# A change to a kernel

A Trainium2 kernel in raw Bass. Each change is traced through the code before it is run; then its result is given, and at the end why.

## The inputs

From the reference program:

~~~python
kernel_name = 'mk_seq_postln_d1_jaxref_r8_39df27'
_drawn_inputs = setup_inputs
def setup_inputs(seed: int=0):
    np.random.seed(seed)
    _w = jnp.asarray
    def _L0_attn_setup():
        import jax, jax.numpy as jnp
        import numpy as np
        D_MODEL = 128
        NUM_HEADS = 16
        D_K = D_MODEL // NUM_HEADS
        ROPE_THETA = 10000.0
        def _apply_rope(t):
            S, dk = (t.shape[-2], t.shape[-1])
            inv_freq = 1.0 / ROPE_THETA ** (jnp.arange(0, dk, 2) / dk)
            angles = jnp.outer(jnp.arange(S), inv_freq)
            cos = jnp.repeat(jnp.cos(angles), 2, axis=-1).astype(t.dtype)
            sin = jnp.repeat(jnp.sin(angles), 2, axis=-1).astype(t.dtype)
            t_even = t[..., 0::2]
            t_odd = t[..., 1::2]
            t_rot = jnp.stack([-t_odd, t_even], axis=-1).reshape(t.shape)
            return t * cos + t_rot * sin
        key = jax.random.key(seed)
        kx, kq, kk, kv, ko = jax.random.split(key, 5)
        B, S = (4, 256)
        std = (2.0 / (D_MODEL + D_MODEL)) ** 0.5
        def w(k):
            return jax.random.truncated_normal(k, -3.0, 3.0, (D_MODEL, D_MODEL), jnp.float32) * std
        return {'x': jax.random.normal(kx, (B, S, D_MODEL), jnp.float32), 'Wq': w(kq), 'Wk': w(kk), 'Wv': w(kv), 'Wo': w(ko)}
    _L0_attn_in = _L0_attn_setup()
    def _L0_ffn_setup():
        import jax, jax.numpy as jnp
        import numpy as np
        B, S, H, E, F = (2, 256, 128, 8, 512)
        key = jax.random.key(seed)
        k1, k2, k3, k4 = jax.random.split(key, 4)
        h = jax.random.normal(k1, (B, S, H), dtype=jnp.float32)
        Wr = jax.random.normal(k2, (H, E), dtype=jnp.float32) / np.sqrt(H)
        W1 = jax.random.normal(k3, (E, H, F), dtype=jnp.float32) / np.sqrt(H)
        W2 = jax.random.normal(k4, (E, F, H), dtype=jnp.float32) / np.sqrt(F)
        return {'h': h, 'Wr': Wr, 'W1': W1, 'W2': W2}
    _L0_ffn_in = _L0_ffn_setup()
    _d = {'L0_attn_x': _L0_attn_in['x'], 'L0_attn_Wq': _L0_attn_in['Wq'], 'L0_attn_Wk': _L0_attn_in['Wk'], 'L0_attn_Wv': _L0_attn_in['Wv'], 'L0_attn_Wo': _L0_attn_in['Wo'], 'L0_ffn_Wr': _L0_ffn_in['Wr'], 'L0_ffn_W1': _L0_ffn_in['W1'], 'L0_ffn_W2': _L0_ffn_in['W2']}
    _x0 = _d['L0_attn_x']
    _d['L0_attn_x'] = jax.random.normal(jax.random.fold_in(jax.random.key(seed), 1), (4, 1024, 128), dtype=_x0.dtype)
    del _x0
    return _d
def setup_inputs(seed=0):
    import zlib
    import numpy as np
    out = dict(_drawn_inputs(seed))
    spreads = {}
    factors = {}
    for name, (base, spread) in spreads.items():
        noise = np.random.default_rng([zlib.crc32(name.encode()), seed]).standard_normal(out[name].shape)
        drawn = base * np.exp(spread * noise) if base else spread * noise
        out[name] = jnp.asarray(drawn.astype(out[name].dtype))
    for name, factor in factors.items():
        out[name] = (out[name] * factor).astype(out[name].dtype)
    return out
~~~

## The kernel

This version passes the check below. Parts that the changes do not touch are left out, as marked.

~~~python
from contextlib import ExitStack
import numpy as np
import concourse.bass as bass
from concourse import mybir
F32 = mybir.dt.float32
BF16 = mybir.dt.bfloat16
U32 = mybir.dt.uint32
F32R = mybir.dt.float32r
ALU = mybir.AluOpType
ACT = mybir.ActivationFunctionType
AX = mybir.AxisListType
P = 128
D = 128
H = 16
DK = D // H
G = 4
NG = H // G
NEG = -3.0e38
EPS = 1e-5
# ... lines 20 to 26 left out
def score_items():
    out = []
    for half in range(2):
        for j in range(4 * half + 4):
            w = 512 - max(0, P * j - 512 * half)
# ... lines 32 to 42 stand in the diff
NE, NM = len(E_ITEMS), len(M_ITEMS)
M_HALF = sum(1 for m in M_ITEMS if m[0] == 0)
E_HALF = sum(1 for e in E_ITEMS if e[0] == 0)
DIAGONAL = [j >= 4 * half for half, j, _ in E_ITEMS]
PV_GROUPS = sorted({(half, j) for half, j, _ in E_ITEMS})
PV_LAST = [max(n for n, e in enumerate(E_ITEMS) if e[:2] == g) for g in PV_GROUPS]
GROUP_OF = [PV_GROUPS.index(e[:2]) for e in E_ITEMS]
PV_PARTS = [1 if j == 0 else GROUP_OF.count(n) for n, (_, j) in enumerate(PV_GROUPS)]
NPV = len(PV_GROUPS)
IN_SLOT = ("E", "M", "MT", "N", "P", "AT", "O", "XT", "LG", "CT", "D")
LEAD = 7
# ... lines 54 to 59 stand in the diff
def maxima_of(db, g):
    items = [("M", db, g, m) for m in range(NM)]
    return items[:M_HALF + 2] + [("MT", db, g, 0)] + items[M_HALF + 2:]
def frame(db, g, maxima, extra, start=0, stop=NE, late=0):
    e_work = [0 if e < start + late else (512 - max(0, P * j - 512 * half)) * len(heads)
# ... lines 65 to 67 left out
    steps, n = [], 0
# ... lines 69 to 76 left out
def output_steps(db, g, first):
    before = {} if first else {2: [("C", *unit_before(db, g), 1)], 4: [("N", *unit_before(db, g), 1)]}
# ... lines 79 to 81 left out
        before[1] = [("MT", db, g, 1)]
# ... lines 83 to 88 left out
        for e, steps in plan.items():
# ... lines 90 to 97 left out
def ending(db):
    one = lambda kind, m=0: (kind, db, 0, m)
    choice = [one("R", i) for i in range(CHOICE_STEPS)]
    rank = [one("K", i) for i in range(RANK_STEPS)]
# ... lines 102 to 107 left out
def laid(*units):
    return [("V", 1, g, 0) for g in units]
def numbered(steps, pad=True):
    out, n = [], 0
    if pad:
        steps = steps + [("D", 0, 0, i) for i in range(-sum(x[0] in IN_SLOT for x in steps) % SLOTS)]
    for step in steps:
        out.append((*step, n))
        n += step[0] in IN_SLOT
    return out, n
def units_2_3(last):
    if last:
        weights = {5: [("W2", 0, 0, 0)]}
        table = [("B", 0, 0, m) for m in range(TABLE_STEPS)]
        first_tiles = {2: table[:8], 3: table[8:16], 5: table[16:24], 6: table[24:],
                       9: [("BT", 0, 0, 0)] + [("LD", 0, 0, k) for k in range(LOADS_AHEAD)]}
        return (frame(0, 2, maxima_of(0, 3), merge(output_steps(0, 2, False), weights))
# ... lines 125 to 131 stand in the diff
    return (frame(1, 0, maxima_of(1, 1), merge(output_steps(1, 0, False), end0, own))
            + frame(1, 1, maxima_of(1, 2), merge(output_steps(1, 1, False), end1)))
def steps_before():
    steps = [("P", 1, 0, m) for m in (0, 3, 4)] + [("G", 1, 1, i) for i in range(SPLIT_STEPS)] + [("SQ", 1, 0, 1)]
# ... lines 136 to 142 left out
    steps += frame(1, 0, second[LEAD:], extra, start=E_HALF)
# ... lines 144 to 150 stand in the diff
             7: [one("L", 2), one("LS")], 9: [one("L", 3)], 10: [one("L", 4), one("LP")], 12: [one("L", 5)], 13: [one("L", 6)],
             14: [one("XT")], 16: [one("LG", 0)], 17: [one("LG", 1)], 23: [one("CT")]}
    choice = {18 + i: [one("R", m) for m in range(max(0, 5 * i - 2), min(5 * i + 3, CHOICE_STEPS))] for i in range(5)}
    rank = {24 + i: [one("K", 4 * i + j) for j in range(4)] for i in range(4)}
# ... lines 155 to 163 stand in the diff
    steps, n = numbered(units_2_3(True) + [("C", 0, NG - 1, 1)], pad=False)
# ... lines 165 to 171 stand in the diff
        out.append((*step, n))
        n += SLOTS if step[0] in IN_SLOT else 0
    return steps + out, len(steps)
def build(nc, x, Wq, Wk, Wv, Wo, Wr, W1, W2, cos, sin, out):
    B, S, _ = x.shape
    E, _, F = W1.shape
    NT = S // P
    FC = F // P
    T = B * NT
    BLANKS = E - 1
    NUMBERS = GROUP_TILES[0] + 1
    GROUP_T = (T - NT, NT)
    REGION = [(t + 1) * P for t in GROUP_T]
# ... lines 185 to 188 left out
    DW = D + 2
    SCALE = float(DK) ** -0.5
    assert S == 1024 and D == P and F == 512 and E == 8
    before, n_before = steps_before()
    body, n_body = steps_of_batch()
    tail, n_attention = steps_of_tail()
# ... lines 195 to 197 left out
    with ctx:
        def sb(name, shape, dt=F32):
            return ctx.enter_context(nc.sbuf_tensor(name, shape, dt))
        def sem(name):
            return ctx.enter_context(nc.semaphore(name))
        slot = [ctx.enter_context(nc.psum_tensor(f"slot{i}", [P, 2, 512], F32)) for i in range(SLOTS)]
        opsum = [ctx.enter_context(nc.psum_tensor(f"opsum{i}", [P, 512], F32)) for i in range(2)]
        ident = sb("ident", [P, P])
# ... lines 206 to 209 left out
        neg_half = sb("neg_half", [P, NT])
        blank = sb("blank", [P, E + BLANKS + 1, DW])
        counts = sb("counts", [P, NUMBERS], mybir.dt.int32)
        first_rows = sb("first_rows", [P, 2, E])
# ... lines 214 to 216 left out
        xall = sb("xall", [P, T, D])
# ... lines 218 to 222 left out
        x_rows = [nc.dram_tensor(f"x_rows{i}", (E * REGION[i] + BLANKS * P, DW), F32).ap() for i in range(2)]
        y_rows = nc.dram_tensor("y_rows", ((2 * T + E + BLANKS) * P, D), F32).ap()
# ... lines 225 to 236 left out
        rope = wide_rope[:, 0:S]
# ... lines 238 to 244 stand in the diff
        stq = [sb(f"stq{g}", [P, 2, 2, 512]) for g in range(NG)]
        stk = [early[:, 2 * S * g:2 * S * (g + 1)].rearrange("p (h k) -> p h k", h=2) for g in range(2)]
        stk += [sb(f"stk{g}", [P, 2, S])[:, :, :] for g in range(2, NG)]
# ... lines 248 to 255 left out
        res = rest[:, :].rearrange("p (t d) -> p t d", t=NT)
        sq = rope.rearrange("p (t d) -> p t d", t=NT)
# ... lines 258 to 260 left out
        rs = sb("rs", [P, 4, NT])
        row_f = sb("row_f", [P, 2, NT])
        tbl = cosT[:, 0:8 * GROUP_TILES[0]].rearrange("p (i t) -> p i t", i=8)
        x1 = (sb("x1", [P, NT, DW]), wide_rope[:, :].rearrange("p (t d) -> p t d", t=NT))
        y_of = sb("y_of", [P, 2, NT])
        xr = sb("xr", [P, 2, NT], U32)
        XB, SB, YB = 16, 4, 8
        def over(name, shape, at):
            return nc.alloc_sbuf_tensor_at(name, shape, F32, offset=at)
        yk = [over(f"yk{b}", [P, 2, NT, D], stq_at + 8 * S * b) for b in range(B)]
        xins = over("xins", [P, XB, DW], vaug_at)
        xin = [xins[:, i, :] for i in range(XB)]
# ... lines 273 to 276 left out
        stats = vraw[:, 0, 0:B * 4 * NT].rearrange("p (b i t) -> p b i t", b=B, i=4)
        x_ps = [opsum[0][:, 0:P], slot[1][:, 0, 0:P]]
        y_ps = [opsum[1][:, 0:D], slot[1][:, 1, 0:D]]
        hid_ps = [slot[0][:, i, :] for i in range(2)]
        q_dram = nc.dram_tensor("q_dram", (B, H, 2, DK, S), F32).ap()
        k_dram = nc.dram_tensor("k_dram", (B, H, 4, DK, S), F32).ap()
        x_in = sem("x_in")
        x_rest_in = sem("x_rest_in")
        ident_done = sem("ident_done")
        zeroed = [sem(f"zeroed{g}") for g in range(NG)]
# ... lines 287 to 291 left out
        vaug_done = sem("vaug_done")
        split_chain = sem("split_chain")
        parts_out = sem("parts_out")
        stack_in = [sem(f"stack_in{g}") for g in range(NG)]
# ... lines 296 to 299 left out
        osb_done = sem("osb_done")
# ... lines 301 to 310 stand in the diff
        x1_twin = sem("x1_twin")
        x1_kept = sem("x1_kept")
# ... lines 313 to 325 left out
        tile_in = [sem(f"tile_in{i}") for i in range(XB)]
# ... lines 327 to 330 left out
        hid_out = sem("hid_out")
# ... lines 332 to 339 stand in the diff
        out_ready = sem("out_ready")
        out_stored = sem("out_stored")
        PART_STORES, STACK_LOADS = 16 * 6, 16 * 10
        N_CONSTS = 19 + 2 * NG
        UNITS = NG * B
        phase = ctx.enter_context(ExitStack())
# ... lines 346 to 356 stand in the diff
            n = next(x[4] for x in steps if x[:4] == (kind, db, g, m))
            s, used = slot_of(b, n)
            eng.wait_ge(left[s], used + 1)
        def place(heads, h, w):
            return h % 2, (h // 2) * w if len(heads) == G else 0
# ... lines 362 to 379 stand in the diff
            elif m == 1:
                eng.wait_ge(norm_chain, 4 * b + 1)
# ... lines 382 to 421 stand in the diff
            if m == 0:
                taken(eng, b, steps_with(b), "LG", 0, 0, 1)
            elif m == 2:
                eng.wait_ge(rt_exp, b + 1)
            else:
                eng.wait_ge(rt_chain, RT * b + m)
# ... lines 428 to 448 left out
            elif m == 17:
                ins = v.tensor_scalar(y_of[:, :, :], y_of[:, :, :], 1.0, float(NT * P), ALU.mult, ALU.add)
            elif m == 18:
                ins = v.tensor_tensor(rs[:, 2, :], rs[:, 0, :], rs[:, 1, :], ALU.add)
# ... lines 453 to 466 stand in the diff
                ins = v.tensor_tensor(g, before_it[:, 0], run[:, 0:NT, :], ALU.add)
# ... lines 468 to 485 stand in the diff
            elif m == 1:
                ops.tensor_scalar(parts[:, which, 0, :].bitcast(U32), rope.bitcast(U32), HIGH_BITS, None,
# ... lines 488 to 492 left out
        def _(sp):
            xv = x.rearrange("b (t p) d -> p (b t) d", p=P)
            sp.dma_start(xall[:, 0:NT, :], xv[:, 0:NT, :]).then_inc(x_in, 16)
            for dst, src in ((wq, Wq), (wk, Wk), (wv, Wv), (wo, Wo), (cosT, cos), (sinT, sin)):
                sp.dma_start(dst[:, :], src).then_inc(w_in, 16)
            sp.dma_start(xall[:, NT:, :], xv[:, NT:, :]).then_inc(x_rest_in, 16)
            sp.dma_start(wr[:, :], Wr).then_inc(wr_in, 16)
            sp.dma_start(w1s[:, :, :], W1.rearrange("e h f -> h e f")).then_inc(we_in, 16)
            def store_parts(bb, which):
                sp.wait_ge(split_chain, SPLIT_STEPS * (2 * bb + 2 - which))
                for at, part in enumerate(((0, 1), (0, 0, 1, 1))[which]):
                    sp.dma_start((q_dram, k_dram)[which][bb, :, at], parts[:, which, part, :]).then_inc(parts_out, 16)
            def load_stack(bb, g):
                sp.wait_ge(parts_out, PART_STORES * (bb + 1))
                for a in range(2):
                    heads = q_dram[bb, G * g:G * g + G].rearrange("(j a) n d s -> a (n d) j s", a=2)[a]
# ... lines 509 to 523 left out
            for i in range(2):
                for t in range(BLANKS):
                    if i == 0 and t == 0:
                        sp.wait_ge(consts, N_CONSTS)
                    at = E * REGION[i] + P * t
                    sp.dma_start(x_rows[i][at:at + P, :], blank[:, E + t, :]).then_inc(spare_in, 16)
            def row_tails(i):
                sp.wait_ge(table_done, TABLE_STEPS * (i + 1))
                for e in range(E):
                    row = sp.value_load(tinfo[i][0:1, 2, e:e + 1], min_val=REGION[i] * e, max_val=REGION[i] * (e + 1) - P)
                    sp.dma_start(x_rows[i][bass.ds(row, P), :], blank[:, e, :]).then_inc(tails_in, 16)
            def load_tile(k):
                i = group_of(k)
                if within(k) == 0:
                    sp.wait_ge(scattered, 16 * 2 * sum(GROUP_T[:i + 1]))
                    sp.wait_ge(tails_in, 16 * E * (i + 1))
                    sp.wait_ge(spare_in, 16 * 2 * BLANKS)
                if k == 0:
                    sp.wait_ge(pv_done, 1 + NPV * (UNITS - 1))
                if k >= XB:
                    sp.wait_ge(y_stored[(k - XB) % YB], 16 * ((k - XB) // YB + 1))
# ... lines 545 to 558 stand in the diff
                        store_parts(b + db, m)
                    if kind == "SK":
                        if steps is before:
                            sp.wait_ge(zeroed[g], 3)
                        else:
                            sp.wait_ge(pv_done, 1 + NPV * (NG * b + g + 1))
# ... lines 565 to 567 left out
                    if kind == "W2":
                        sp.wait_ge(pv_done, 1 + NPV * (NG * b + 2))
                        sp.dma_start(w2s[:, :, :, :], W2.rearrange("e (c p) h -> p e c h", p=P)).then_inc(w2_in, 16)
                    if kind == "BT":
                        row_tails(g)
# ... lines 573 to 584 stand in the diff
            pe.wait_ge(ident_done, 2)
            pe.wait_ge(x_in, 16)
            def pv_group(b, steps, db, g, n, part):
                half, j = PV_GROUPS[n]
# ... lines 589 to 593 left out
                if j == 0 and part == 0:
                    if half == 0:
                        pe.wait_ge(vaug_done, u + 1)
                    pe.wait_ge(osb_done, 2 * u + 1 + half)
                for h in range(G):
                    k = next(k for k in range(NE) if GROUP_OF[k] == n and h in E_ITEMS[k][2])
                    bank, col = place(E_ITEMS[k][2], h, w)
                    mm = nc.tensor.matmul(opsum[half][32 * h:32 * h + 32, 512 - w + first:512 - w + last],
                                          vaug[g][:, j, h, :], probs[k % RING][:, bank, col + first:col + last],
                                          start=(j == 0), stop=(j == 4 * half + 3), skip_group_check=True)
                if part + 1 == PV_PARTS[n]:
                    mm.then_inc(pv_done, 1)
            def fill(b, steps, kind, db, g, m, n):
                s, used = slot_of(b, n)
                ps = slot[s]
                if not (steps is before and n < SLOTS):
                    pe.wait_ge(left[s], used)
# ... lines 611 to 620 stand in the diff
                        pe.wait_ge(w_in, 96)
                        pe.wait_ge(wrot, 4)
                    if m < 5:
                        w = (wq, wqr, wk, wkr)[m - 1]
                        for c in range(2):
                            mm = nc.tensor.matmul(ps[:, c, :], w[:, :], xT[:, 512 * c:512 * c + 512],
                                                  start=True, stop=True)
                    else:
                        for t in range(NT):
                            mm = nc.tensor.matmul(at(t), xT[:, P * t:P * t + P], wv[:, :], start=True, stop=True,
                                                  skip_group_check=True)
                elif kind == "M":
                    half, i, part, keys, heads = M_ITEMS[m]
# ... lines 634 to 638 left out
                    for h in heads:
# ... lines 640 to 642 left out
                        mm = nc.tensor.matmul(ps[:, bank, col:col + keys], stq[g][rows, half, j, P * (i % 4):P * (i % 4) + P].bitcast(F32R),
# ... lines 644 to 750 left out
            def section(b, steps):
                waiting = []
                for kind, db, g, m, n in steps:
# ... lines 754 to 765 left out
                    if kind == "E":
                        while waiting:
                            wdb, wg, group, part = waiting[0]
                            item = PV_LAST[group]
                            late = part == 1
# ... lines 771 to 774 left out
                    if kind == "E":
                        if m in PV_LAST:
                            group = PV_LAST.index(m)
                            waiting += [(db, g, group, part) for part in range(PV_PARTS[group])]
# ... lines 779 to 782 left out
        def _(act):
            act.sem_inc(osb_done, 2)
            def first_weights(k):
# ... lines 786 to 788 left out
                    act.wait_ge(table_done, TABLE_STEPS * (group_of(k) + 1))
# ... lines 790 to 796 stand in the diff
                for kind, db, g, m, n in steps:
# ... lines 798 to 802 left out
                    if kind == "P" and m == 5:
                        act.wait_ge(filled[s], used + 1)
                        if steps is not before:
                            act.wait_ge(vaug_done, NG * (b + 1))
                        nc.scalar.activation(vraw[:, :, :].rearrange("p a c -> p (a c)"), flat,
                                             ACT.Copy).then_inc(left[s], 1)
                    if kind == "E":
                        half, j, heads = E_ITEMS[m]
                        if not (steps is before and g == 0 and m < RING):
                            e = m - RING
                            act.wait_ge(pv_done, 2 + NPV * (NG * (b + db) + g + e // NE) + GROUP_OF[e % NE])
# ... lines 814 to 817 left out
                    if kind == "C":
                        act.wait_ge(pv_done, 1 + NPV * (NG * (b + db) + g) + (NPV if m else 4))
# ... lines 820 to 823 left out
                    if kind == "XT":
                        act.wait_ge(x1_done, b + 1)
                        nc.scalar.activation(x1[1][:, :, 0:D], x1[0][:, :, 0:D], ACT.Copy).then_inc(x1_twin, 1)
# ... lines 827 to 829 left out
                    if kind == "T":
                        if m < ALL_TILES:
                            first_weights(m)
# ... lines 833 to 841 stand in the diff
            def stack_keys(g):
                for a in range(2):
                    ones = slice(TILE_ROWS * a + PRODUCT_ROWS, TILE_ROWS * (a + 1))
# ... lines 845 to 847 left out
            for w, r in ((wq, wqr), (wk, wkr)):
                pair = w[:, :].rearrange("p (c two) -> p c two", two=2)
                rot = r[:, :].rearrange("p (c two) -> p c two", two=2)
                nc.vector.tensor_scalar(rot[:, :, 0], pair[:, :, 1], -1.0, None, ALU.mult).then_inc(wrot, 1)
                nc.vector.tensor_copy(rot[:, :, 1], pair[:, :, 0]).then_inc(wrot, 1)
            def section(b, steps):
                for kind, db, g, m, n in steps:
# ... lines 855 to 873 left out
                    if kind == "M":
# ... lines 875 to 878 left out
                        if len(heads) == G:
                            src = ps[:, :, 0:2 * keys].rearrange("p a (j k) -> p a j k", j=2)
                            dst = out_[:, :, :, q]
                        else:
                            src = ps[:, :, 0:keys]
                            dst = out_[:, :, heads[0] // 2, q]
                        nc.vector.tensor_reduce(dst, src, AX.X, ALU.max, negate=True).then_inc(left[s], 1)
# ... lines 886 to 893 left out
                    if kind == "N":
# ... lines 895 to 899 left out
                        nc.vector.tensor_tensor(
                            attn[:, 4 * m:4 * m + 4, G * DK * g:G * DK * (g + 1)].rearrange("p t (h c) -> p t h c", h=G),
                            view[:, :, :, 0:DK], rsum[:, m, :, :].unsqueeze(3).to_broadcast([P, 4, G, DK]),
# ... lines 903 to 913 stand in the diff
                        nc.vector.tensor_copy(rt[0][:, :, :].rearrange("p t e -> p (t e)")[:, now], ps[:, 0, now]
# ... lines 915 to 917 left out
                    if kind == "CT":
                        dve.wait_ge(filled[s], used + 1)
# ... lines 920 to 926 stand in the diff
                    if kind == "B":
                        table(g, m)
                    if kind == "T":
                        if m < ALL_TILES:
                            dve.wait_ge(x_turned, m + 1)
                            nc.vector.tensor_copy(xinT[m % SB][:, :], x_ps[m % 2]).then_inc(xT_out, 1)
# ... lines 933 to 970 stand in the diff
                dve.wait_ge(left[s], used + 1)
                if half:
                    nc.vector.tensor_tensor(whole, whole, negm[:, g % 2, 2, :], ALU.min).then_inc(max_chain, 1)
                    dve.wait_ge(max_chain, 3 * u + 2)
                whole = whole.rearrange("p (a k) -> p a k", a=2)
                nc.vector.tensor_scalar(high.bitcast(U32), whole.bitcast(U32), HIGH_BITS, None, ALU.bitwise_and
# ... lines 977 to 984 stand in the diff
                n_e, rows_of = run[:, 0, :], first_rows[:, i, :]
                share, n_tiles, shift = (tbl[:, at, 0:E] for at in (0, 1, 3))
                end = tbl[:, 2, 0:E + 1]
                row, expert, tiles_over = (tbl[:, at, 0:nt] for at in (4, 6, 7))
# ... lines 989 to 995 left out
                if m == 0:
                    dve.wait_ge(rt_chain, RT * (B - 1 + i))
# ... lines 998 to 1038 left out
        def _(pool):
# ... lines 1040 to 1077 left out
            for g in range(NG):
                nc.gpsimd.memset(vaug[g][:, :, :, :], 0.0).then_inc(consts, 1)
            pool.wait_ge(consts, 19 + NG)
# ... lines 1081 to 1090 stand in the diff
            def section(b, steps):
                for kind, db, g, m, n in steps:
                    if kind == "G" and m % 2 == 0 and steps is not before:
                        if m == 0:
# ... lines 1095 to 1150 stand in the diff
def rope_tables(S):
    inv = (1.0 / 10000.0 ** (np.arange(0, DK, 2, dtype=np.float32) / np.float32(DK))).astype(np.float32)
    angles = np.outer(np.arange(S, dtype=np.float32), inv).astype(np.float32)
    lay = lambda t: np.ascontiguousarray(np.tile(np.repeat(t.astype(np.float32), 2, axis=-1).T, (H, 1)))
    return lay(np.cos(angles)), lay(np.sin(angles))
_INS = ["L0_attn_x", "L0_attn_Wq", "L0_attn_Wk", "L0_attn_Wv", "L0_attn_Wo", "L0_ffn_Wr", "L0_ffn_W1", "L0_ffn_W2"]
def kernel(**inputs):
# ... lines 1158 to 1160 left out
    B, S, _ = inputs["L0_attn_x"].shape
# ... lines 1162 to 1171 left out
~~~

## The check

Each version is built for the chip and then run in the instruction-level simulator with its race detector on. The run must end, and the outputs must be finite and agree with the reference within bounds. A version can fail by a data race, a semaphore race, a deadlock, NaN or inf, wrong values, a read of memory that it has not written, or a refusal by the build. The simulator fills memory that was never written with NaN and refuses most reads of bytes that still belong to an earlier tile.

## Change 1, to the kernel above

~~~diff
--- before.py
+++ after.py
@@ -32,11 +32,12 @@
             out += [(half, j, (0, 1, 2, 3))] if w <= 256 else [(half, j, (0, 1)), (half, j, (2, 3))]
     return out
 def max_items():
+    spans = [(i, 0, P * (i + 1)) for i in range(4)] + [(i, 1, P * (i - 3)) for i in range(4, 8)]
+    spans += [(i, 0, 512) for i in range(4, 8)]
     out = []
-    for i in range(8):
-        for part, keys in enumerate([512, P * (i - 3)] if i >= 4 else [P * (i + 1)]):
-            whole = keys <= 256
-            out += [(i // 4, i, part, keys, heads) for heads in ([(0, 1, 2, 3)] if whole else [(0, 1), (2, 3)])]
+    for i, part, keys in spans:
+        whole = keys <= 256
+        out += [(i // 4, i, part, keys, heads) for heads in ([(0, 1, 2, 3)] if whole else [(0, 1), (2, 3)])]
     return out
 E_ITEMS = score_items()
 M_ITEMS = max_items()
@@ -54,6 +55,7 @@
 M_FIXED = 220
 LN_STEPS, CHOICE_STEPS, RANK_STEPS, SPLIT_STEPS, TABLE_STEPS = 7, 22, 16, 3, 25
 N_EXPERTS = 8
+NORM_ON_DVE = (0, 1, 3, 4)
 GROUP_TILES = [2 * 24 + N_EXPERTS - 1, 2 * 8 + N_EXPERTS - 1]
 ALL_TILES = sum(GROUP_TILES)
 LOADS_AHEAD = 10
@@ -125,7 +127,7 @@
                 + frame(0, 3, [], merge(output_steps(0, 3, False), first_tiles)))
     return (frame(0, 2, maxima_of(0, 3), merge(output_steps(0, 2, False), projection_plan()))
             + frame(0, 3, maxima_of(1, 0), merge(output_steps(0, 3, False), {
-                0: [("SK", 1, 1, 0)], 6: laid(0), 7: laid(1), 8: laid(2), 10: [("SK", 1, 2, 0)]}), late=4))
+                0: [("SK", 1, 1, 0)], 6: laid(0), 7: laid(1), 8: laid(2), 10: [("SK", 1, 2, 0)]}), late=2))
 def units_0_1():
     end0, end1 = ending(0)
     own = {6: [("SK", 1, 3, 0)], 8: laid(3)}
@@ -144,7 +146,7 @@
     steps += frame(1, 1, maxima_of(1, 2), output_steps(1, 1, False))
     return numbered(steps)
 def steps_of_batch():
-    return numbered([("X", 1, 0, 0)] + units_2_3(False) + units_0_1())
+    return numbered(units_2_3(False) + units_0_1())
 def beside_tiles(one):
     z = lambda b, *ms: [("Z", 0, b, m) for m in ms]
     chain = {0: [("N", 0, NG - 1, 1)], 2: [one("AT")], 4: [one("O", 0)], 5: [one("O", 1)], 6: [one("L", 0), one("L", 1)],
@@ -155,9 +157,9 @@
     table = {28 + i: [("B", 0, 1, m) for m in range(4 * i, min(4 * i + 4, TABLE_STEPS))] for i in range(7)}
     scatter = {28 + t: [one("S", t)] for t in range(16)}
     load = {k: [("LD", 0, 0, k + LOADS_AHEAD)] for k in range(ALL_TILES - LOADS_AHEAD)}
-    sums = {57: z(0, 0), 60: z(0, 1) + z(1, 0), 62: z(0, 2), 63: z(0, 3, 4) + z(1, 1) + z(2, 0), 64: z(0, 5, 6), 65: z(1, 2),
-            66: z(0, 7, 8) + z(2, 1), 67: z(1, 3, 4), 68: z(0, 9) + z(1, 5, 6), 69: z(0, 10, 11), 70: z(1, 7, 8), 71: z(2, 2),
-            72: z(1, 9) + z(2, 3, 4), 73: z(1, 10, 11), 74: z(2, 5, 6), 75: z(2, 7, 8), 76: z(2, 9), 78: z(2, 10, 11)}
+    sums = {57: z(0, 0), 60: z(1, 0), 62: z(0, 1), 63: z(0, 2, 3) + z(2, 0), 64: z(0, 4, 5), 65: z(1, 1), 66: z(0, 6, 7, 8),
+            67: z(1, 2, 3), 68: z(0, 9, 10), 69: z(1, 4, 5), 70: z(2, 1), 71: z(1, 6, 7, 8), 72: z(2, 2, 3), 73: z(1, 9, 10),
+            74: z(2, 4, 5), 75: z(2, 6, 7, 8), 76: z(2, 9, 10)}
     return merge(chain, choice, rank, table, {35: [("BT", 0, 1, 0)]}, scatter, load, sums)
 def steps_of_tail():
     one = lambda kind, m=0: (kind, 0, 0, m)
@@ -165,7 +167,8 @@
     beside, end = beside_tiles(one), []
     for k in range(ALL_TILES + 2):
         end += [("T", 0, 0, k)] + beside.get(k, [])
-    end += [("Z", 0, 3, m) for m in range(12)]
+    halves = [("Z", half, 3, 0) for half in range(2)] + [("Z", half, 3, m) for half in range(2) for m in range(1, 6)]
+    end += halves + [("Z", half, 3, m) for half in range(2) for m in range(6, 11)]
     n += (SLOTS - 1 - n) % SLOTS
     out = []
     for step in end:
@@ -238,7 +241,6 @@
         rest = sb("rest", [P, S])
         parts = sb("parts", [P, 2, 2, S])
         vraw = sb("vraw", [P, NT, D])
-        xnext = vraw
         vaug_at = nc.sbuf_base
         vaug = [sb(f"vaug{g}", [P, NT, G, 32]) for g in range(NG)]
         stq_at = nc.sbuf_base
@@ -301,10 +303,6 @@
         norm_chain = sem("norm_chain")
         dve_recip = sem("dve_recip")
         max_chain = sem("max_chain")
-        pool_settled = sem("pool_settled")
-        dve_settled = sem("dve_settled")
-        act_settled = sem("act_settled")
-        xnext_done = sem("xnext_done")
         ln_sq = sem("ln_sq")
         ln_var = sem("ln_var")
         ln_pow = sem("ln_pow")
@@ -332,8 +330,7 @@
         y_made = sem("y_made")
         y_out = sem("y_out")
         y_stored = [sem(f"y_stored{i}") for i in range(YB)]
-        yk_in = [sem(f"yk_in{b}") for b in range(B)]
-        summed = sem("summed")
+        yk_in = [sem(f"yk_in{b}") for b in range(B + 1)]
         mixed = sem("mixed")
         squared = sem("squared")
         sq_summed = sem("sq_summed")
@@ -346,11 +343,11 @@
         block = phase.enter_context(nc.Block())
         def sections(eng, do):
             do(-1, before)
-            with eng.Fori(0, B - 1) as b:
+            for b in range(B - 1):
                 do(b, body)
             do(B - 1, tail)
         def slot_of(b, n):
-            if isinstance(b, int) and b < 0:
+            if b < 0:
                 return n % SLOTS, n // SLOTS
             return n % SLOTS, n_before // SLOTS + n // SLOTS + b * (n_body // SLOTS)
         def taken(eng, b, steps, kind, db, g, m):
@@ -362,18 +359,16 @@
         def width(half, j):
             return 512 - max(0, P * j - 512 * half)
         def tokens(b):
-            return slice(NT * b, NT * b + NT) if isinstance(b, int) else bass.ds(b * NT, NT)
+            return slice(NT * b, NT * b + NT)
         def bc(s_):
             return s_.unsqueeze(2).to_broadcast([P, s_.shape[1], D])
-        def norm_squares(pool, settled, k, y, sq):
+        def norm_squares(pool, k, y, sq):
             pool.wait_ge(norm_chain, 4 * k + 3)
-            settled()
             nc.gpsimd.tensor_tensor(sq, y, y, ALU.mult).then_inc(ln_sq, 1)
-        def norm_power(pool, settled, k):
+        def norm_power(pool, k):
             pool.wait_ge(ln_var, k + 1)
-            settled()
             nc.gpsimd.tensor_tensor(stat[:, 3, :], stat[:, 0, :], neg_half[:, :], ALU.pow).then_inc(ln_pow, 1)
-        def layer_norm(eng, v, settled, b, m):
+        def layer_norm(eng, v, b, m):
             if m == 0:
                 taken(eng, b, steps_with(b), "O", 0, 0, 1)
                 v.tensor_reduce(stat[:, 0, :], res, AX.X, ALU.add).then_inc(norm_chain, 1)
@@ -382,40 +377,36 @@
                 v.tensor_scalar(stat[:, 1, :], stat[:, 0, :], 1.0 / D, 0.0, ALU.mult, ALU.add).then_inc(norm_chain, 1)
             elif m == 2:
                 eng.wait_ge(norm_chain, 4 * b + 2)
-                settled()
                 v.tensor_tensor(res, res, bc(stat[:, 1, :]), ALU.subtract).then_inc(norm_chain, 1)
             elif m == 3:
                 eng.wait_ge(ln_sq, b + 1)
                 v.tensor_reduce(stat[:, 2, :], sq, AX.X, ALU.add).then_inc(norm_chain, 1)
             elif m == 4:
                 eng.wait_ge(norm_chain, 4 * b + 4)
-                settled()
                 v.tensor_scalar(stat[:, 0, :], stat[:, 2, :], 1.0 / D, EPS, ALU.mult, ALU.add).then_inc(ln_var, 1)
             elif m == 5:
                 eng.wait_ge(ln_pow, b + 1)
                 eng.wait_ge(x1_free, b + 1)
-                settled()
                 v.tensor_tensor(x1[0][:, :, 0:D], res, bc(stat[:, 3, :]), ALU.mult).then_inc(x1_done, 1)
             else:
                 eng.wait_ge(x1_done, b + 1)
-                settled()
                 v.tensor_copy(xall[:, tokens(b), :], x1[0][:, :, 0:D]).then_inc(x1_kept, 1)
+        def part_of(i, half):
+            return slice(0, NT) if i < B - 1 else slice(NT // 2 * half, NT // 2 * (half + 1))
         def steps_with(b):
-            return tail if isinstance(b, int) else body
+            return tail if b == B - 1 else body
         def over_experts(s_):
             return s_.unsqueeze(2).to_broadcast([P, s_.shape[1], E])
         def over_tiles(s_):
             return s_.unsqueeze(1).to_broadcast([P, NT, E])
-        def fold(eng, v, settled, b, m, out_, in_, scratch, op):
-            if isinstance(b, int):
+        def fold(eng, v, b, m, out_, in_, scratch, op):
+            if b == B - 1:
                 return v.tensor_reduce(out_, in_, AX.X, op)
             four, two = scratch[:, :, 0:4], scratch[:, :, 4:6]
             v.tensor_tensor(four, in_[:, :, 0:4], in_[:, :, 4:8], op).then_inc(folded, 1)
             eng.wait_ge(folded, 2 * (FOLDS * b + m) + 1)
-            settled()
             v.tensor_tensor(two, four[:, :, 0:2], four[:, :, 2:4], op).then_inc(folded, 1)
             eng.wait_ge(folded, 2 * (FOLDS * b + m) + 2)
-            settled()
             return v.tensor_tensor(out_, two[:, :, 0], two[:, :, 1], op)
         def choose(eng, v, b, m):
             cut, ex, _, cand, tmp = (x[:, :, :] for x in rt)
@@ -453,14 +444,13 @@
             elif m == 19:
                 ins = v.reciprocal(rs[:, 3, :], rs[:, 2, :])
             else:
-                ins = v.tensor_tensor(x1[m - 20][:, :, D + 1], rs[:, m - 20, :], rs[:, 3, :], ALU.mult)
+                ins = v.scalar_tensor_tensor(x1[m - 20][:, :, D + 1], rs[:, m - 20, :], 2.0, rs[:, 3, :], ALU.mult, ALU.mult)
             ins.then_inc(rt_chain, 1)
-        def rank(eng, v, settled, b, m):
+        def rank(eng, v, b, m):
             cut, ex, g, cand, tmp = (x[:, :, :] for x in rt)
             if m == 0:
                 taken(eng, b, steps_with(b), "CT", 0, 0, 0)
             eng.wait_ge(rt_chain, RT * b + CHOICE_STEPS + m)
-            settled()
             if m < NT:
                 ins = v.tensor_tensor(run[:, m + 1, :], run[:, m, :], before_it[:, 1, m, :], ALU.add)
             elif m == 8:
@@ -468,18 +458,18 @@
             elif m == 9:
                 ins = v.tensor_copy(run[:, 0, :], run[:, NT, :])
             elif m == 10:
-                ins = v.tensor_tensor(cand, g, over_tiles(first_rows[:, int(isinstance(b, int)), :]), ALU.add)
+                ins = v.tensor_tensor(cand, g, over_tiles(first_rows[:, int(b == B - 1), :]), ALU.add)
             elif m == 11:
                 ins = v.tensor_tensor(ex, cand, cut, ALU.mult)
             elif m == 12:
                 ins = v.tensor_tensor(g, cand, tmp, ALU.mult)
             elif m in (13, 14):
-                ins = fold(eng, v, settled, b, m - 13, row_f[:, m - 13, :], ex if m == 13 else g, cand, ALU.add)
+                ins = fold(eng, v, b, m - 13, row_f[:, m - 13, :], ex if m == 13 else g, cand, ALU.add)
             else:
                 ins = v.tensor_copy(xr[:, :, :], row_f[:, :, :])
             ins.then_inc(rt_chain, 1)
         def split_step(eng, ops, bb, which, m):
-            if m or not which or not isinstance(bb, int):
+            if m or not which or bb:
                 eng.wait_ge(split_chain, SPLIT_STEPS * (2 * bb + 1 - which) + m)
             if m == 0:
                 ops.tensor_tensor(rope, tcos[:, :], tsin[:, :], ALU.add).then_inc(split_chain, 1)
@@ -545,14 +535,15 @@
                 row = sp.value_load(tinfo[i][0:1, 1, within(k):within(k) + 1], min_val=0,
                                     max_val=E * REGION[i] + (BLANKS - 1) * P)
                 sp.dma_start(xin[k % XB], x_rows[i][bass.ds(row, P), :]).then_inc(tile_in[k % XB], 16)
-            def load_sums(b):
-                tiles = ALL_TILES if b == B - 1 else GROUP_TILES[0]
-                for i in range(YB):
-                    sp.wait_ge(y_stored[i], 16 * len(range(i, tiles, YB)))
+            def load_sums(i, half):
+                tiles = ALL_TILES if i == B - 1 else GROUP_TILES[0]
+                for k in range(YB):
+                    sp.wait_ge(y_stored[k], 16 * len(range(k, tiles, YB)))
+                now = part_of(i, half)
                 for k in range(2):
-                    at = (k * T + b * NT) * P
-                    sp.dma_start(yk[b][:, k], y_rows[at:at + NT * P].rearrange("(t p) d -> p t d", p=P)
-                                 ).then_inc(yk_in[b], 16)
+                    at = (k * T + i * NT) * P
+                    sp.dma_start(yk[i][:, k, now], y_rows[at + P * now.start:at + P * now.stop].rearrange("(t p) d -> p t d", p=P)
+                                 ).then_inc(yk_in[i + half], 16)
             def section(b, steps):
                 for kind, db, g, m, n in steps:
                     if kind == "SQ":
@@ -573,12 +564,13 @@
                     if kind == "LD":
                         load_tile(m)
                     if kind == "Z" and m == 0:
-                        load_sums(g)
-                    if kind == "Z" and m == 11:
-                        sp.wait_ge(out_ready, g + 1)
-                        sp.dma_start(out[g].rearrange("(t p) d -> p t d", p=P), yk[g][:, 1]).then_inc(out_stored, 16)
+                        load_sums(g, db)
+                    if kind == "Z" and m == 10:
+                        now = part_of(g, db)
+                        sp.wait_ge(out_ready, g + db + 1)
+                        sp.dma_start(out[g].rearrange("(t p) d -> p t d", p=P)[:, now], yk[g][:, 1, now]).then_inc(out_stored, 16)
             sections(sp, section)
-            sp.wait_ge(out_stored, 16 * B)
+            sp.wait_ge(out_stored, 16 * (B + 1))
         @block.tensor
         def _(pe):
             pe.sem_inc(pv_done, 1)
@@ -611,10 +603,9 @@
                 at = lambda t: ps[:, t // 4, P * (t % 4):P * (t % 4) + P]
                 if kind == "P" and m == 0:
                     for t in range(NT):
-                        src = xall[:, t, :] if steps is before else xnext[:, t, :]
-                        if steps is not before and t == 0:
-                            pe.wait_ge(xnext_done, b + 1)
-                        mm = nc.tensor.transpose(at(t), src, ident[:, :])
+                        if b + db == 1 and t == 0:
+                            pe.wait_ge(x_rest_in, 16)
+                        mm = nc.tensor.transpose(at(t), xall[:, NT * (b + db) + t, :], ident[:, :])
                 elif kind == "P":
                     if m == 3:
                         taken(pe, b, steps, "P", 1, 0, 0)
@@ -790,7 +781,6 @@
                 e = act.value_load(tinfo[group_of(k)][0:1, 0, within(k):within(k) + 1], min_val=0, max_val=E - 1)
                 if k >= SB:
                     act.wait_ge(hid_made, k - SB + 1)
-                    act.sem_inc(act_settled, 1)
                 nc.scalar.activation(w1e[k % SB], w1s[:, bass.ds(e, 1), :].rearrange("p e f -> p (e f)"),
                                      ACT.Copy).then_inc(w1_there, 1)
             def section(b, steps):
@@ -833,9 +823,9 @@
                         if m >= 2:
                             act.wait_ge(hid_made, m - 1)
                             nc.scalar.activation(hid[(m - 2) % SB], hid_ps[m % 2], ACT.Relu).then_inc(hid_out, 1)
-                    if kind == "Z" and m == 6:
-                        act.wait_ge(mixed, 4 * g + 4)
-                        nc.scalar.activation(yk[g][:, 0], yk[g][:, 1], ACT.Square).then_inc(squared, 1)
+                    if kind == "Z" and m == 5:
+                        act.wait_ge(mixed, 4 * (g + db) + 4)
+                        nc.scalar.activation(yk[g][:, 0, part_of(g, db)], yk[g][:, 1, part_of(g, db)], ACT.Square).then_inc(squared, 1)
             sections(act, section)
         @block.vector
         def _(dve):
@@ -903,11 +893,11 @@
                             ALU.mult).then_inc(left[s], 1)
                     if kind == "O":
                         dve.wait_ge(filled[s], used + 1)
-                        now = slice(NT * b + 4 * m, NT * b + 4 * m + 4) if isinstance(b, int) else bass.ds(b * NT + 4 * m, 4)
+                        now = slice(NT * b + 4 * m, NT * b + 4 * m + 4)
                         nc.vector.tensor_tensor(res[:, 4 * m:4 * m + 4, :], ps[:, m, :].rearrange("p (c d) -> p c d", d=D),
                                                 xall[:, now, :], ALU.add).then_inc(left[s], 1)
-                    if kind == "L" and (steps is tail or m in (0, 1, 3)):
-                        layer_norm(dve, nc.vector, settled, b, m)
+                    if kind == "L" and (steps is tail or m in NORM_ON_DVE):
+                        layer_norm(dve, nc.vector, b, m)
                     if kind == "LG":
                         dve.wait_ge(filled[s], used + 1)
                         now = slice(4 * E * m, 4 * E * m + 4 * E)
@@ -920,7 +910,7 @@
                         nc.vector.tensor_copy(before_it[:, :, :, :].rearrange("p w t e -> p (w t e)"),
                                               ps[:, 0, 0:2 * NT * E]).then_inc(left[s], 1)
                     if kind == "K" and steps is tail:
-                        rank(dve, nc.vector, settled, b, m)
+                        rank(dve, nc.vector, b, m)
                     if kind == "D":
                         dve.wait_ge(filled[s], used + 1)
                         dve.sem_inc(left[s], 1)
@@ -933,38 +923,39 @@
                         if m >= 2:
                             scale_y(m - 2)
                     if kind == "Z":
-                        sum_up(g, m)
+                        sum_up(g, db, m)
             def scale_y(k):
                 dve.wait_ge(y_made, k + 1)
                 if k >= YB:
                     dve.wait_ge(y_stored[k % YB], 16 * (k // YB))
-                nc.vector.tensor_scalar(y[k % YB], y_ps[k % 2], xin[k % XB][:, D + 1:D + 2], None, ALU.mult
-                                        ).then_inc(y_out, 1)
-            def sum_up(i, m):
+                nc.vector.scalar_tensor_tensor(y[k % YB], y_ps[k % 2], xin[k % XB][:, D + 1:D + 2], xin[k % XB][:, 0:D],
+                                               ALU.mult, ALU.add).then_inc(y_out, 1)
+            def sum_up(i, half, m):
                 v = nc.vector
-                total = yk[i][:, 1]
-                if m == 2:
-                    dve.wait_ge(summed, i + 1)
-                    v.tensor_tensor(total, total, yk[i][:, 0], ALU.add).then_inc(mixed, 1)
+                now, n = part_of(i, half), i + half
+                total, square = yk[i][:, 1, now], yk[i][:, 0, now]
+                if m == 1:
+                    dve.wait_ge(yk_in[n], 32)
+                    v.tensor_tensor(total, total, square, ALU.add).then_inc(mixed, 1)
+                elif m == 2:
+                    dve.wait_ge(mixed, 4 * n + 1)
+                    v.tensor_reduce(stats[:, i, 0, now], total, AX.X, ALU.add).then_inc(mixed, 1)
                 elif m == 3:
-                    dve.wait_ge(mixed, 4 * i + 1)
-                    v.tensor_reduce(stats[:, i, 0, :], total, AX.X, ALU.add).then_inc(mixed, 1)
+                    dve.wait_ge(mixed, 4 * n + 2)
+                    v.tensor_scalar(stats[:, i, 1, now], stats[:, i, 0, now], 1.0 / D, None, ALU.mult).then_inc(mixed, 1)
                 elif m == 4:
-                    dve.wait_ge(mixed, 4 * i + 2)
-                    v.tensor_scalar(stats[:, i, 1, :], stats[:, i, 0, :], 1.0 / D, None, ALU.mult).then_inc(mixed, 1)
-                elif m == 5:
-                    dve.wait_ge(mixed, 4 * i + 3)
-                    v.tensor_tensor(total, total, bc(stats[:, i, 1, :]), ALU.subtract).then_inc(mixed, 1)
+                    dve.wait_ge(mixed, 4 * n + 3)
+                    v.tensor_tensor(total, total, bc(stats[:, i, 1, now]), ALU.subtract).then_inc(mixed, 1)
+                elif m == 6:
+                    dve.wait_ge(squared, n + 1)
+                    v.tensor_reduce(stats[:, i, 2, now], square, AX.X, ALU.add).then_inc(sq_summed, 1)
                 elif m == 7:
-                    dve.wait_ge(squared, i + 1)
-                    v.tensor_reduce(stats[:, i, 2, :], yk[i][:, 0], AX.X, ALU.add).then_inc(sq_summed, 1)
-                elif m == 8:
-                    dve.wait_ge(sq_summed, i + 1)
-                    v.tensor_scalar(stats[:, i, 0, :], stats[:, i, 2, :], 1.0 / D, EPS, ALU.mult, ALU.add
+                    dve.wait_ge(sq_summed, n + 1)
+                    v.tensor_scalar(stats[:, i, 0, now], stats[:, i, 2, now], 1.0 / D, 4 * EPS, ALU.mult, ALU.add
                                     ).then_inc(ln_var, 1)
-                elif m == 10:
-                    dve.wait_ge(ln_pow, B + i + 1)
-                    v.tensor_tensor(total, total, bc(stats[:, i, 3, :]), ALU.mult).then_inc(out_ready, 1)
+                elif m == 9:
+                    dve.wait_ge(ln_pow, B + n + 1)
+                    v.tensor_tensor(total, total, bc(stats[:, i, 3, now]), ALU.mult).then_inc(out_ready, 1)
             def split_max(b, u, g, half, s, used):
                 whole = negm[:, g % 2, half, :]
                 high, low = (mparts[:, g % 2, half, :, part, :] for part in range(2))
@@ -977,8 +968,6 @@
                                         ).then_inc(max_chain, 1)
                 dve.wait_ge(max_chain, 3 * u + (3 if half else 1))
                 nc.vector.tensor_tensor(low, whole, high, ALU.subtract).then_inc(max_split, 1)
-            def settled():
-                dve.sem_inc(dve_settled, 1)
             def table(i, m):
                 v = nc.vector
                 nt, region = GROUP_TILES[i], float(REGION[i])
@@ -1081,10 +1070,7 @@
             for g in range(NG):
                 nc.gpsimd.memset(vaug[g][:, :, :, DK:DK + 1], 1.0).then_inc(consts, 1)
             pool.wait_ge(consts, N_CONSTS)
-            def settled():
-                pool.sem_inc(pool_settled, 1)
             def lay_v(g):
-                settled()
                 nc.gpsimd.tensor_copy(vaug[g][:, :, :, 0:DK],
                                       vraw[:, :, G * DK * g:G * DK * (g + 1)].rearrange("p t (h c) -> p t h c", h=G)
                                       ).then_inc(vaug_done, 1)
@@ -1095,56 +1081,44 @@
                             taken(pool, b, steps, "P", 1, 0, 2 * g + 2)
                             pool.wait_ge(parts_out, PART_STORES * (b + db))
                         split_step(pool, nc.gpsimd, b + db, g, m)
-                    if kind == "X":
-                        pool.wait_ge(x_rest_in, 16)
-                        pool.wait_ge(vaug_done, NG * (b + 1))
-                        settled()
-                        nc.gpsimd.tensor_copy(xnext[:, :, :], xall[:, tokens(b + 1), :]).then_inc(xnext_done, 1)
                     if kind == "V":
                         if (steps is before or steps is body) and g == 0:
                             taken(pool, b, steps, "P", 1, 0, 5)
                         if steps is not before:
                             pool.wait_ge(pv_done, 1 + NPV * (NG * b + g + 1))
                         lay_v(g)
-                    if kind == "L" and steps is body and m not in (0, 1, 3):
-                        layer_norm(pool, nc.gpsimd, settled, b, m)
+                    if kind == "L" and steps is body and m not in NORM_ON_DVE:
+                        layer_norm(pool, nc.gpsimd, b, m)
                     if kind == "LS":
-                        norm_squares(pool, settled, b, res, sq)
+                        norm_squares(pool, b, res, sq)
                     if kind == "LP":
-                        norm_power(pool, settled, b)
+                        norm_power(pool, b)
                     if kind == "K" and steps is body:
-                        rank(pool, nc.gpsimd, settled, b, m)
+                        rank(pool, nc.gpsimd, b, m)
                     if kind == "S":
                         if m == 0:
                             pool.wait_ge(rt_chain, RT * b + RT)
-                            settled()
                             pool.wait_ge(x1_twin, b + 1)
-                            settled()
                         t, k = m // 2, m % 2
                         nc.gpsimd.indirect_dma_start(
-                            x_rows[int(isinstance(b, int))], bass.IndirectOffsetOnAxis(ap=xr[:, k, t:t + 1], axis=0), x1[k][:, t, :], None
+                            x_rows[int(b == B - 1)], bass.IndirectOffsetOnAxis(ap=xr[:, k, t:t + 1], axis=0), x1[k][:, t, :], None
                         ).then_inc(scattered, 16)
                     if kind == "F":
                         pool.wait_ge(scattered, 16 * 2 * NT * (b + 1))
                         pool.sem_inc(x1_free, 1)
                     if kind == "T" and m >= 2:
                         send_y(m - 2)
-                    if kind == "Z" and m == 1:
-                        pool.wait_ge(yk_in[g], 32)
-                        pool.wait_ge(x1_kept, g + 1)
-                        nc.gpsimd.tensor_tensor(yk[g][:, 0], yk[g][:, 0], xall[:, tokens(g), :], ALU.add).then_inc(summed, 1)
-                    if kind == "Z" and m == 9:
-                        pool.wait_ge(ln_var, B + g + 1)
-                        nc.gpsimd.tensor_tensor(stats[:, g, 3, :], stats[:, g, 0, :], neg_half[:, :], ALU.pow
+                    if kind == "Z" and m == 8:
+                        now = part_of(g, db)
+                        pool.wait_ge(ln_var, B + g + db + 1)
+                        nc.gpsimd.tensor_tensor(stats[:, g, 3, now], stats[:, g, 0, now], neg_half[:, now], ALU.pow
                                                 ).then_inc(ln_pow, 1)
             def send_y(k):
                 pool.wait_ge(y_out, k + 1)
-                settled()
                 nc.gpsimd.indirect_dma_start(
                     y_rows, bass.IndirectOffsetOnAxis(ap=xin[k % XB][:, D:D + 1].bitcast(U32), axis=0), y[k % YB], None
                 ).then_inc(y_stored[k % YB], 16)
             pool.wait_ge(run_zero, 1)
-            settled()
             sections(pool, section)
         phase.close()
         attention.close()
~~~

### Trace

1. The hunks, in order.
 - `max_items`: order of the maxima items for query tiles 4 to 7 (PE scores, DVE reductions into `negm`).
 - `NORM_ON_DVE = (0, 1, 3, 4)`: norm step 4 moves from Pool to DVE.
 - `late=4` becomes `late=2` in the body's unit 3.
 - `X` leaves the body; `xnext` (alias of `vraw`), `xnext_done`, `summed` and three `*_settled` semaphores go.
 - `sums` schedule and the end of the tail: Z steps run 0..10, batch 3 in two halves.
 - `yk_in` has B+1 = 5 semaphores.
 - `Fori` becomes a Python loop; `isinstance(b, int)` tests become tests on values.
 - Weight column `x1[..][:, :, D+1]` is doubled by `scalar_tensor_tensor`.
 - SP: `load_sums(i, half)`, split output stores, final wait 16*(B+1).
 - PE: transposes read `xall` directly, with a wait on `x_rest_in`.
 - ACT: Square on a part; DVE: `scale_y` adds the x row, `sum_up` renumbered, 4*EPS.
 - Pool: X, the x addition of Z and every `settled()` go.

2. Maxima items. Half 0 gives 1+1+2+2 = 6, so M_HALF stays 6. Half 1, part 1 has keys 128, 256, 384, 512: 1+1+2+2 = 6; part 0 gives 4*2 = 8. NM stays 20. The pairs (part, keys) are unchanged: part 0 is 512 and part 1 is P*(i-3). Does `split_max` read a half-done maximum? It takes the min of `negm[:, g % 2, 1, :]` and `negm[:, g % 2, 2, :]` after a wait on a slot's `left`. MT 1 stands after all 20 items, and all reductions are on DVE, whose queue is strict FIFO. MT 0 stands after item 7 and needs items 0..5, still the first six. Part 1 results only land earlier in their own index 2. The lines that index by `part` (644, 875-878) are left out, but they receive the same tuples.

3. `late=2`. M items of (1,0) start nearer to E item 2 than to 4. Could PE block for ever on the stack of unit (1,0)? The printed frame-3 table holds only SK 1 and SK 2, so SK 0 belongs to earlier work, and its wait is `1 + NPV * (NG * b + 0 + 1)`, the end of unit 0, long before frame 3. An earlier M can only wait longer.

4. Unrolling. With b = 0, 1, 2 in the body, `slot_of` gives the same integers as the register form. `steps_with(b)` gives `tail` only for 3. `first_rows[:, int(b == B - 1), :]` and `x_rows[int(b == B - 1)]` give 0, 0, 0, 1. In `split_step`, the condition was true for a loop register; now `bb` is 0 in the first section and 1, 2, 3 in the body, the same truth values. `fold` keeps the three-step form for 0..2, so `folded` counts stay 2*(FOLDS*b+m)+1 and +2. X was not in IN_SLOT, so slot numbers do not shift.

5. PE reading `xall`. In the first section b + db = 0, guarded by `pe.wait_ge(x_in, 16)`. For b = 0, b + db = 1 and t = 0: `pe.wait_ge(x_rest_in, 16)`. Batches 2 and 3 follow in PE order. Does DVE's O read of `xall` for b = 1 still have an order with that load? DVE waits on `filled`, raised by PE after its wait. Can step L 6 overwrite `xall` before PE reads it? L 6 of batch n follows that batch's O, which descends from its transpose. Ordered.

6. What else did X order? It wrote `vraw` after `vaug_done`; ACT's P 5 has its own `act.wait_ge(vaug_done, NG * (b + 1))`, so the write of new V values follows the last `lay_v`. X also carried Pool's progress to PE. Buffers shared between batches: `res` is read by Pool's L 5, which raises `x1_done`, awaited by `XT` on ACT and so before the logits. `rope`/`sq` share `wide_rope` with `x1[1]`; NT*DW = 1040 columns explains the width, so there is no second rope half that another engine fills. `rope`'s next writer is split step 0 behind Pool's F wait on `scattered`; the place of F in the list is left out, but it did not move.

7. L 4 on DVE. It waits `norm_chain` 4b+4 (L 3 done), writes `stat[:, 0]`, raises `ln_var` to b+1. Pool's `norm_power` waits `ln_var >= k+1`. Does Pool still know that `sq` was read before it writes `rope` again? L 3 -> norm_chain -> L 4 -> ln_var -> Pool: yes. The next L 0 overwrites `stat[:, 0]` after R steps that depend on `ln_pow` through `x1_done` and the logits. `norm_chain` is still raised four times a batch.

8. Removed `settled()`. Each was a sequencer increment that nobody awaited in the printed lines. As nobody awaited them, no data order is lost. The true waits before each instruction (`rt_chain`, `folded`, `y_out`, `x1_twin`) remain. Pool instructions on different partitions are not mixed: each elementwise step reads its own partitions. Left-out callers of `settled` cannot be checked.

9. Arithmetic. Column D+1 is now 2*g_k. `scale_y` gives 2*g_k*y_k + x. The two rows of one token sum to 2*(x + g0*y0 + g1*y1), which is twice the former total. The variance is four times as large, and `4 * EPS` matches: (4v + 4e)^-0.5 * 2c = (v + e)^-0.5 * c. Correct.

10. Operands of `scale_y`: one PSUM tensor (`y_ps`), one SBUF tensor `xin[..][:, 0:D]`, one SBUF [P,1] scalar. The Vector engine allows one PSUM tensor input, and there is a single SBUF tensor input. Is `xin[k % XB]` overwritten before this later read? `load_tile` for k >= 16 waits `y_stored` of k-16, which follows `send_y` and `y_out`. The x columns were loaded by the same DMA as the scalar. Blank rows go to spare destinations. For steps 20 and 21 both inputs are `rs` rows, the immediate is 2.0, and all start at partition 0.

11. Shared counter `mixed`. DVE order: z(0,1)@62, (0,2,3)@63, (0,4)@64, (1,1)@65, (1,2,3)@67, (1,4)@69, (2,1)@70, (2,2,3)@72, (2,4)@74. Values run 1..4, 5..8, 9..12. The tail gives half 0 13..16, then half 1 17..20. Waits 4n+1, +2, +3 match m = 2, 3, 4; ACT's 4n+4 matches m = 5. Does an interleaving let another batch's increment satisfy a wait? No group starts before its predecessor's m = 4.

12. `squared`, `sq_summed`, `ln_var`, `ln_pow`, `out_ready`: m = 5..9 per n occur in order n = 0..4 (m = 6 at 66, 71, 75, then tail half 0, half 1). `ln_var` has 4 from the norms, so n = 0 waits for 5; n = 4 waits for 9, the last value. `ln_pow` is alike.

13. Possible cycle at k = 68: SP waits `out_ready >= 1`. DVE m = 9 needs Pool m = 8 at 66, which needs DVE m = 7 at 66, which needs ACT's Square at 64. The last `LD` is at 67, before SP blocks, and it loads tile 77. At 57 SP waits for group 0's tiles up to 54, sent at T 56. No cycle.

14. Halves. `part_of(3, 0)` is 0:4 and `part_of(3, 1)` is 4:8; source rows are offset by `P * now.start`, 512 rows against a [P, 4, D] destination. Each `yk_in` gets 2*16 = 32, with the full count awaited. Square writes `yk[:, 0]` after `mixed` 4n+4, past the sum's read. Output stores number 3 + 2 = 5, matching 16*(B+1) = 80. The half-1 load cannot touch half 0's columns.

15. Weighing. No fault was found in the printed lines. The riskiest new access is PE's direct read of `xall` for batch 1, closed by `pe.wait_ge(x_rest_in, 16)`; next is the added x term in `scale_y`, closed by the wait on `y_stored` in `load_tile`. The residual risk lies in left-out aliases and schedules that the X chain may have covered. The forecast is a pass.

Verdict before the run: it passes the check (chance of passing: 84 in 100).

### Result

The version passed the check. It also gave the right result on a Trainium2 chip.

## Why change 1 passed

A near version failed with a semaphore race:

~~~text
SemaphoreRace: DVE (I-15935) waits for semaphore $184 yk_in3 >= 32, which can be met by SP (I-1840) (incremented it to 16), SP (I-1841) (incremented it to 32) and also by SP (I-1850) (incremented it to 48), SP (I-1851) (incremented it to 64): on hardware the wait may pass after either.
~~~

From that version to this one:

~~~diff
--- before.py
+++ after.py
@@ -168,6 +168,5 @@
     for k in range(ALL_TILES + 2):
         end += [("T", 0, 0, k)] + beside.get(k, [])
-    halves = [("Z", half, 3, m) for m in range(2) for half in range(2)]
-    halves += [("Z", 0, 3, 2), ("Z", 0, 3, 3), ("Z", 0, 3, 4), ("Z", 0, 3, 5), ("Z", 1, 3, 2), ("Z", 1, 3, 3), ("Z", 1, 3, 4), ("Z", 1, 3, 5)]
+    halves = [("Z", half, 3, 0) for half in range(2)] + [("Z", half, 3, m) for half in range(2) for m in range(1, 6)]
     end += halves + [("Z", half, 3, m) for half in range(2) for m in range(6, 11)]
     n += (SLOTS - 1 - n) % SLOTS
@@ -332,5 +331,5 @@
         y_out = sem("y_out")
         y_stored = [sem(f"y_stored{i}") for i in range(YB)]
-        yk_in = [sem(f"yk_in{b}") for b in range(B)]
+        yk_in = [sem(f"yk_in{b}") for b in range(B + 1)]
         mixed = sem("mixed")
         squared = sem("squared")
@@ -545,5 +544,5 @@
                     at = (k * T + i * NT) * P
                     sp.dma_start(yk[i][:, k, now], y_rows[at + P * now.start:at + P * now.stop].rearrange("(t p) d -> p t d", p=P)
-                                 ).then_inc(yk_in[i], 16)
+                                 ).then_inc(yk_in[i + half], 16)
             def section(b, steps):
                 for kind, db, g, m, n in steps:
@@ -937,5 +936,5 @@
                 total, square = yk[i][:, 1, now], yk[i][:, 0, now]
                 if m == 1:
-                    dve.wait_ge(yk_in[i], 32 * (half + 1))
+                    dve.wait_ge(yk_in[n], 32)
                     v.tensor_tensor(total, total, square, ALU.add).then_inc(mixed, 1)
                 elif m == 2:
~~~

The most fragile place is the split load of batch 3. The tail puts `("Z", half, 3, 0)` for both halves first, so SP issues four loads with no wait on the first two. Each load adds 16.

The passing code raises `yk_in[i + half]`, so half 0 uses `yk_in[3]` and half 1 uses `yk_in[4]`. Each receives 2 × 16 = 32, and `dve.wait_ge(yk_in[n], 32)` asks for exactly that total. The `B + 1` semaphores make index 4 exist.

The near version raised `yk_in[i]` for both halves and waited for `32 * (half + 1)`. Its message names I-1840 and I-1841 (to 16 and 32) and I-1850 and I-1851 (to 48 and 64) on `yk_in3`, likely half 0's loads and half 1's. The wait for 32 could then be met by the later pair's increments while half 0 had not fully landed.

The rule comes from the message and from the Trainium skill's DMA page: two DMAs in flight on one semaphore can fill each other's count, because up to 16 engines finish independently. The near version on a chip: not run.

The trace in hindsight. The forecast was right. Step 14 decided it: "Each `yk_in` gets 2*16 = 32, with the full count awaited" holds, and step 12's n = 0..4 matches the five semaphores. It did not spell out that sharing one counter between the halves would race. Step 8 set aside left-out callers of `settled`; step 3's SK 0, step 6's place of F and step 10's "Blank rows go to spare destinations" rested on left-out lines. The simulator pass settles these doubts for the check, and the chip run gave the right result. Step 9's doubled sum with `4 * EPS` is borne out by the values.

To carry over. When one DMA load is split into parts that are issued together and awaited separately, check that each part has its own semaphore and that the wait asks for that part's full total.
